# A change to a kernel

A Trainium2 kernel in raw Bass for eight cores. Each change is traced through the code before it is run; then its result is given, and at the end why.

## The inputs

From the reference program:

~~~python
kernel_name = 'mk_adaln_d1_jaxref_2048_075c8a'
~~~

The reference program's inputs, by name, type and shape, before any split over the cores:

~~~text
L0_attn_x: float32 [4, 2048, 2048]
L0_attn_wq: float32 [2048, 2048]
L0_attn_wk: float32 [2048, 2048]
L0_attn_wv: float32 [2048, 2048]
L0_attn_wo: float32 [2048, 2048]
L0_ffn_w1: float32 [8192, 2048]
L0_ffn_w2: float32 [8192, 2048]
L0_ffn_w3: float32 [2048, 8192]
L0_c: float32 [4, 2048]
L0_wmod: float32 [2048, 12288]
~~~

## The kernel

This version passes the check below. Parts that the changes do not touch are left out, as marked.

~~~python
import math
from contextlib import ExitStack
import numpy as np
import concourse.bass as bass
import concourse.mybir as mybir
from concourse.bass_utils import run_bass_kernel_spmd
F32 = mybir.dt.float32
BF16 = mybir.dt.bfloat16
AF = mybir.ActivationFunctionType
ALU = mybir.AluOpType
AX = mybir.AxisListType
B, T, D, NH, HD = 4, 2048, 2048, 16, 128
DFF = 8192
NKC = D // 128
NFC = DFF // 128
OWN = 1024
NTT = OWN // 128
SCALE_S = 1.0 / math.sqrt(HD)
MAGIC = 12582912.0
MODV = (2, 4, 3, 5)
TWO_PI = 2.0 * math.pi
CW1 = float(np.float32(TWO_PI))
# ... lines 23 to 25 left out
PI_HALF = float(np.float32(math.pi / 2))
PI_HALF_LO = float(np.float64(math.pi / 2) - np.float64(np.float32(math.pi / 2)))
PI_F = float(np.float32(math.pi))
NU = NH * NTT
# ... lines 30 to 56 left out
ITEMS = []
# ... lines 58 to 65 left out
INDEX = {it: n for n, it in enumerate(ITEMS)}
FREED = []
for n, it in enumerate(ITEMS):
    FREED.append(n // 2 + 1)
DONE = {it: n + 1 for it, n in INDEX.items()}
ROPE_ORDER = [n for n, it in enumerate(ITEMS) if it[0] in "KQ"]
ROPED = {ITEMS[n]: m for m, n in enumerate(ROPE_ORDER)}
PIECES = [("k", 0), ("q", 0)]
# ... lines 74 to 77 left out
PIECE = {pc: n for n, pc in enumerate(PIECES)}
def piece_item(n):
    kind, i = PIECES[n]
    return {"k": ("K", i, 3), "q": ("Q", i, 1), "m": ("M", i // 2, 0)}[kind]
def piece_done(n):
    return DONE[piece_item(n)]
UNIT_OF = {it: u for u in range(NU) for it in unit_items(u) if it}
PIECES_AT = {u: [n for n in range(5, len(PIECES))
                 if UNIT_OF.get(piece_item(n - 5), -1) + 1 == u] for u in range(NU)}
NABS = 128
def build(nc):
    x_d = nc.dram_tensor("x", [T, D], F32, kind="ExternalInput").ap()
    cvec_d = nc.dram_tensor("cvec", [128, NKC], F32, kind="ExternalInput").ap()
    pos_d = nc.dram_tensor("pos", [1, T], F32, kind="ExternalInput").ap()
    wmc_d = nc.dram_tensor("wmc", [8, 128, NKC, 512], F32, kind="ExternalInput").ap()
    wmr_d = nc.dram_tensor("wmr", [D, 4 * D], F32, kind="ExternalInput").ap()
    wq_d = nc.dram_tensor("wq", [NH, 128, NKC, 128], F32, kind="ExternalInput").ap()
    wk_d = nc.dram_tensor("wk", [NH, 128, NKC, 128], F32, kind="ExternalInput").ap()
    wv_d = nc.dram_tensor("wv", [4, 128, NKC, 512], F32, kind="ExternalInput").ap()
    wo_d = nc.dram_tensor("wo", [4, 128, NKC, 512], F32, kind="ExternalInput").ap()
    w1_d = nc.dram_tensor("w1", [NFC, 128, NKC * 128], F32, kind="ExternalInput").ap()
    w2_d = nc.dram_tensor("w2", [NFC, 128, NKC * 128], F32, kind="ExternalInput").ap()
    w3_d = nc.dram_tensor("w3", [4 * 16, 128, 4 * 512], F32, kind="ExternalInput").ap()
    out_d = nc.dram_tensor("out", [OWN, D], F32, kind="ExternalOutput").ap()
    y_d = nc.dram_tensor("yspill", [NH, 128, OWN], BF16, kind="Internal").ap()
    x2_d = nc.dram_tensor("x2spill", [OWN, D], F32, kind="Internal").ap()
    row_d = nc.dram_tensor("modrow", [4, D], F32, kind="Internal").ap()
# ... lines 105 to 109 left out
    def sb(name, shape, dtype, kb):
        return nc.alloc_sbuf_tensor_at(name, shape, dtype, offset=base + int(kb * 1024)).ap()
    idf = sb("idf", [128, 128], F32, 0)
    onf = sb("onf", [128, 128], F32, 0.5)
# ... lines 114 to 120 left out
    cst = sb("cst", [128, 4], F32, 4.09375)
    st = sb("st", [128, 24], F32, 4.125)
    mv = sb("mv", [128, 4], F32, 4.25)
# ... lines 124 to 128 left out
    tk = sb("tk", [128, 16], F32, 4.4375)
# ... lines 130 to 159 left out
    xres = sb("xres", [128, 2 * 2048], F32, 97)
    atmp = sb("atmp", [128, 1024], F32, 129)
    h2b = [sb("h2a", [128, 2048], F32, 181), sb("h2b", [128, 2048], F32, 69)]
    qtb = [sb("qta", [128, 2048], BF16, 77), sb("qtb", [128, 2048], BF16, 197)]
    gab = sb("gab", [128, 2048], F32, 189)
    cbb = sb("cbb", [128, 2048], F32, 165)
    sbb = sb("sbb", [128, 2048], F32, 173)
# ... lines 167 to 178 left out
    etmp = sb("etmp", [128, 2 * 512], F32, 153)
    xo = [sb("xoa%d" % i, [128, 512], F32, 157 + 2 * i) for i in range(4)]
    xo += [sb("xob%d" % i, [128, 512], F32, 197 + 2 * i) for i in range(4)]
    dg1 = sb("dg1", [128, 128], F32, 207)
    assert base + int(207.5 * 1024) <= nc.sbuf_top
    PA = nc.alloc_psum_tensor("PA", [128, 2048], F32).ap()
    PB = nc.alloc_psum_tensor("PB", [128, 1024], F32).ap()
    PC = nc.alloc_psum_tensor("PC", [128, 1024], F32).ap()
    stack = ExitStack()
    def sem(name):
        return stack.enter_context(nc.semaphore(name))
    def sems(name, n):
        return [sem("%s%d" % (name, i)) for i in range(n)]
# ... lines 192 to 194 left out
    ga_ld, cs_ld, gb_ld = sem("ga_ld"), sem("cs_ld"), sem("gb_ld")
    xr_ld, x2_st = sems("xr_ld", 2), sems("x2_st", 2)
# ... lines 197 to 201 left out
    v_max, v_bias, v_gate = sem("v_max"), sem("v_bias"), sem("v_gate")
    v_rec, v_norm, v_tc, v_row = sem("v_rec"), sem("v_norm"), sem("v_tc"), sem("v_row")
    v_ws, v_ev, v_x2, v_bn2, v_ag2 = sem("v_ws"), sem("v_ev"), sem("v_x2"), sem("v_bn2"), sem("v_ag2")
    v_rs2, v_cb, v_mx2, v_tk, v_q = sem("v_rs2"), sem("v_cb"), sem("v_mx2"), sem("v_tk"), sem("v_q")
    v_dg, v_du = sem("v_dg"), sem("v_du")
    v_t, v_tern, v_u1, v_h, v_mx = sem("v_t"), sem("v_tern"), sem("v_u1"), sem("v_h"), sem("v_mx")
    v_bd, v_qt, v_q3, v_acc, v_out = sem("v_bd"), sem("v_qt"), sem("v_q3"), sem("v_acc"), sem("v_out")
    a_rope, a_silu, a_std, a_ln, a_exp = (
        sem("a_rope"), sem("a_silu"), sem("a_std"), sem("a_ln"), sem("a_exp"))
    a_abs, a_std2, a_h2, a_sq2 = sem("a_abs"), sem("a_std2"), sem("a_h2"), sem("a_sq2")
    a_rt, a_qm, a_q12, a_mg, a_su, a_sqh, a_bd = (
        sem("a_rt"), sem("a_qm"), sem("a_q12"), sem("a_mg"), sem("a_su"), sem("a_sqh"), sem("a_bd"))
    p_sb, p_sq, p_init = sem("p_sb"), sem("p_sq"), sem("p_init")
    pe_mod, pe_ln, pe_g, pe_s, pe_t = (
        sem("pe_mod"), sem("pe_ln"), sem("pe_g"), sem("pe_s"), sem("pe_t"))
    pe_ws, pe_wo, pe_qt, pe_du, pe_f, pe_bd = (
        sem("pe_ws"), sem("pe_wo"), sem("pe_qt"), sem("pe_du"), sem("pe_f"), sem("pe_bd"))
    pe_f2, pe_acc = sem("pe_f2"), sem("pe_acc")
    def part(t, i, n):
        return t[:, i * n:(i + 1) * n]
    G = [part(PC, 0, 512), part(PC, 1, 512)]
    TB = [part(PB, 0, 512).bitcast(BF16), part(PB, 1, 512).bitcast(BF16)]
    LNB = [part(PA, i, 512).bitcast(BF16) for i in range(4)] + TB
# ... lines 225 to 229 left out
    ACC = [part(PA, i, 512) for i in range(4)] + [part(PB, i, 512) for i in range(2)] + G
# ... lines 231 to 234 left out
    LAST_PROJ = DONE[("Q", 15, 1)]
    mxt, amx, ainv, s3, dd, ms, rs3, m3 = [part(tok8, i, 8) for i in range(8)]
    def freed_for(items):
        need = [0, 0]
        for it in items:
            n = INDEX[it]
            need[n % 2] = max(need[n % 2], FREED[n])
        return need
    def chunk(n):
        return flat[n // 128][(n % 128) * 131072:(n % 128 + 1) * 131072].rearrange(
            "(p n) -> p n", p=128)
    def ring_of(tau, hf):
        return 3 * tau + hf if tau < 128 else 384 + 2 * (tau - 128) + hf
    def sync_program(e):
# ... lines 249 to 263 left out
        def load_abs(n):
            e.dma_start(out=part(absr, n % 4, 1024), in_=chunk(n)).then_inc(abs_ld[n % 4], 16)
# ... lines 266 to 296 left out
        e.wait_ge(pe_g, DONE[("AV", 63, 0)])
        e.dma_start(out=part(xres, 0, 2048), in_=x_d[0:128, :]).then_inc(xr_ld[0], 16)
        e.wait_ge(a_abs, NABS)
        e.wait_ge(v_abs, NABS)
        e.dma_start(out=cbb[:, :], in_=row_d[1:2, :].broadcast_to((128, D))).then_inc(cs_ld, 16)
        e.dma_start(out=sbb[:, :], in_=row_d[2:3, :].broadcast_to((128, D))).then_inc(cs_ld, 16)
        e.dma_start(out=part(xres, 1, 2048), in_=x_d[128:256, :]).then_inc(xr_ld[1], 16)
        for tt in range(NTT):
            e.wait_ge(v_x2, 2 * tt + 2)
            e.dma_start(out=x2_d[tt * 128:(tt + 1) * 128, :],
                        in_=part(xres, tt % 2, 2048)).then_inc(x2_st[tt % 2], 16)
            if tt + 2 < NTT:
                e.wait_ge(x2_st[tt % 2], 16 * (tt // 2 + 1))
                e.wait_ge(a_h2, tt + 1)
                e.dma_start(out=part(xres, tt % 2, 2048),
                            in_=x_d[(tt + 2) * 128:(tt + 3) * 128, :]).then_inc(xr_ld[tt % 2], 16)
        def slot_free(n):
            m = n - 4
            if m < 0:
                e.wait_ge(v_cb, 8)
                e.wait_ge(p_sb, 8)
            elif m < 384 and m % 3 == 2:
                e.wait_ge(a_abs, NABS + m // 3 + 1)
            elif m < 384:
                e.wait_ge(v_t, 2 * (m // 3) + m % 3 + 1)
            else:
                e.wait_ge(v_t, 256 + m - 384 + 1)
        def load_tile(tau):
            src = (w1_d, w2_d)[tau % 2][tau // 2] if tau < 128 else w3_d[tau - 128]
            for hf in range(2):
                n = ring_of(tau, hf)
                slot_free(n)
                e.dma_start(out=part(wld, n % 4, 1024),
                            in_=part(src, hf, 1024)).then_inc(w_ld[n % 4], 16)
            if tau < 128:
                n = 3 * tau + 2
                slot_free(n)
                e.dma_start(out=part(wld, n % 4, 1024),
                            in_=chunk(256 + tau)).then_inc(w_ld[n % 4], 16)
# ... lines 336 to 340 left out
        def load_x2(m):
            dgq, tt = m // 8, m % 8
            e.dma_start(out=xo[tt][:, :],
                        in_=x2_d[tt * 128:(tt + 1) * 128, dgq * 512:(dgq + 1) * 512]).then_inc(
                x2_ld[tt], 16)
        def store_out(m):
            dgq, tt = m // 8, m % 8
            e.wait_ge(v_out, m + 1)
            e.dma_start(out=out_d[tt * 128:(tt + 1) * 128, dgq * 512:(dgq + 1) * 512],
                        in_=xo[tt][:, :]).then_inc(out_st[tt], 16)
# ... lines 351 to 364 left out
        for tt in range(8):
            store_out(24 + tt)
        for tt in range(8):
            e.wait_ge(out_st[tt], 16 * 4)
    def gpsimd_program(e):
# ... lines 370 to 374 left out
        def load_piece(n):
            kind, i = PIECES[n]
            if n >= 5:
                e.wait_ge(pe_g, piece_done(n - 5))
            if kind == "m":
                v, kc = MODV[i // 16] - 2, i % 16
                src = wmr_d[kc * 128:(kc + 1) * 128, v * D:(v + 1) * D]
            else:
                src = (wk_d if kind == "k" else wq_d)[i].rearrange("p k n -> p (k n)")
            e.dma_start(out=part(wrg, n % 5, 2048), in_=src).then_inc(wr_ld[n % 5], 16)
        def load_wv(g):
            if g:
                e.wait_ge(pe_g, DONE[("V", g - 1, 15)])
            e.dma_start(out=wvb[:, :], in_=wv_d[g].rearrange("p k n -> p (k n)")).then_inc(wv_ld, 16)
        def load_wo(c):
            e.dma_start(out=wob[c][:, :],
                        in_=wo_d[c].rearrange("p k n -> p (k n)")).then_inc(wo_ld[c], 16)
        def rotate(kind, h, t):
# ... lines 393 to 409 left out
            e.tensor_tensor(out=dst[0:64, cs], in0=src[0:64, :], in1=rt2[:, :],
                            op=ALU.add).then_inc(p_kq)
        load_wv(0)
        for n in range(5):
# ... lines 414 to 431 left out
        e.wait_ge(pe_g, LAST_PROJ)
        load_wo(2)
        load_wo(3)
        e.wait_ge(cs_ld, 32)
        for tt in range(NTT):
            e.wait_ge(v_cb, tt + 1)
            e.tensor_tensor(out=h2b[tt % 2][:, :], in0=h2b[tt % 2][:, :], in1=sbb[:, :],
                            op=ALU.add).then_inc(p_sb)
        e.wait_ge(v_q, NTT)
        e.memset(sqacc[:, :], 0.0).then_inc(p_init)
        e.wait_ge(p_init, 1)
        for f in range(NFC):
            e.wait_ge(a_sqh, f + 1)
            if f:
                e.wait_ge(p_sq, f)
            e.tensor_tensor(out=sqacc[:, :], in0=sqacc[:, :], in1=ubuf[:, :],
                            op=ALU.add).then_inc(p_sq)
    def vector_program(e):
        e.memset(cst[:, 0:1], 1e-5)
        e.memset(cst[:, 1:2], 1e-6)
        e.memset(cst[:, 2:3], MAGIC)
        e.memset(tab[:, 3:4], 10000.0)
        e.memset(onf[:, :], 1.0).then_inc(v_const)
        hl2 = hl.rearrange("p (k t) -> p k t", t=2)
        e.wait_ge(a_silu, 1)
        e.tensor_copy(out=hl2[:, :, 0], in_=cvec[:, NKC:2 * NKC]).then_inc(v_hl)
        e.wait_ge(v_hl, 1)
        e.tensor_tensor(out=hl2[:, :, 1], in0=cvec[:, NKC:2 * NKC], in1=hl2[:, :, 0],
                        op=ALU.subtract).then_inc(v_hl)
        e.tensor_copy(out=smat.rearrange("p (k t) -> p k t", t=32),
                      in_=hl2[:, :, 0:1].broadcast_to((128, NKC, 32))).then_inc(v_hl)
        e.wait_ge(ld_small, 64)
        e.tensor_copy(out=idb[:, :], in_=idf[:, :]).then_inc(v_hl)
        e.wait_ge(a_rope, 6)
        for q in range(4):
# ... lines 467 to 474 left out
            e.tensor_scalar(out=rn[:, :], in0=ra[:, :], scalar1=R2PI, scalar2=MAGIC,
                            op0=ALU.mult, op1=ALU.add).then_inc(v_rope)
            e.wait_ge(v_rope, n + 2)
            e.tensor_scalar_add(out=rn[:, :], in0=rn[:, :], scalar1=-MAGIC).then_inc(v_rope)
            if q:
                e.wait_ge(a_rope, 6 + q)
            e.wait_ge(v_rope, n + 3)
            e.scalar_tensor_tensor(out=rr[:, :], in0=rn[:, :], scalar=-CW1, in1=ra[:, :],
                                   op0=ALU.mult, op1=ALU.add).then_inc(v_rope)
            for i, cw in enumerate((CW2, CW3)):
                e.wait_ge(v_rope, n + 4 + i)
                e.scalar_tensor_tensor(out=rr[:, :], in0=rn[:, :], scalar=-cw, in1=rr[:, :],
                                       op0=ALU.mult, op1=ALU.add).then_inc(v_rope)
            e.wait_ge(v_rope, n + 6)
            if tb == 0:
# ... lines 490 to 505 left out
        def ln_evict(m):
            tg, kp = m // 8, m % 8
            e.wait_ge(pe_ln, m + 1)
            for kc in (2 * kp, 2 * kp + 1):
                e.tensor_scalar(out=h_sb[:, kc * T + tg * 512:kc * T + (tg + 1) * 512],
                                in0=part(LNB[m % 6], kc % 2, 512), scalar1=modc[:, kc:kc + 1],
                                scalar2=modc[:, 16 + kc:17 + kc], op0=ALU.mult,
                                op1=ALU.add).then_inc(v_ln)
# ... lines 514 to 583 left out
        def unit_evict(it):
            if it and it[0] == "M":
                add_row(it[1])
        def copy_t(u):
            for hf in range(2):
                e.wait_ge(pe_t, 2 * u + hf + 1)
                e.tensor_copy(out=ptr4[:, 8 * hf:8 * hf + 8, u % 4 * 128:(u % 4 + 1) * 128],
                              in_=TB[hf].rearrange("p (k s) -> p k s", k=8)).then_inc(v_tc)
        def abs_sum(n):
            e.wait_ge(abs_ld[n % 4], 16 * (n // 4 + 1))
            e.tensor_reduce(out=accw[:, n:n + 1], in_=part(absr, n % 4, 1024), axis=AX.X,
                            op=ALU.add, apply_absolute_value=True).then_inc(v_abs)
        for u in range(NU):
            e.wait_ge(pe_s, u + 1)
            e.tensor_reduce(out=nm[:, u % 4:u % 4 + 1], in_=PA[:, :], axis=AX.X, op=ALU.max,
                            negate=True).then_inc(v_max)
            e.wait_ge(v_max, u + 1)
            e.tensor_scalar_mul(out=nm[:, 4 + u % 4:5 + u % 4], in0=nm[:, u % 4:u % 4 + 1],
# ... lines 602 to 614 left out
        copy_t(NU - 1)
        e.wait_ge(a_abs, NABS)
        e.wait_ge(v_abs, NABS)
        e.tensor_reduce(out=wss[:, 0:2], in_=accw[:, 0:256].rearrange("p (w n) -> p w n", w=2),
                        axis=AX.X, op=ALU.add).then_inc(v_ws)
        def residual(tt):
            xt = part(xres, tt % 2, 2048)
            e.wait_ge(xr_ld[tt % 2], 16 * (tt // 2 + 1))
            for c in range(2):
                e.wait_ge(pe_wo, 4 * tt + 2 * c + 2)
                if tt or c:
                    e.wait_ge(v_x2, 2 * tt + c)
                e.tensor_tensor(out=atmp[:, :], in0=part(PA, c, 1024), in1=part(gab, c, 1024),
                                op=ALU.mult).then_inc(v_ev)
                e.wait_ge(v_ev, 2 * tt + c + 1)
                e.tensor_tensor(out=part(xt, c, 1024), in0=part(xt, c, 1024), in1=atmp[:, :],
                                op=ALU.add).then_inc(v_x2)
            e.wait_ge(v_x2, 2 * tt + 2)
            if tt:
                e.wait_ge(v_ag2, tt)
            for c in range(4):
                i = e.bn_stats(out=st[:, c * 6:(c + 1) * 6], in_=part(xt, c, 512))
            i.then_inc(v_bn2)
            e.wait_ge(v_bn2, tt + 1)
            e.bn_aggr(out=mv[:, 0:2], in_=st[:, :]).then_inc(v_ag2)
        def token_scale(tt):
            n = 6 * tt
            e.wait_ge(p_sb, tt + 1)
            e.tensor_reduce(out=tk[:, 1:2], in_=h2b[tt % 2][:, :], axis=AX.X, op=ALU.max,
                            apply_absolute_value=True).then_inc(v_mx2)
            if tt == 0:
                e.wait_ge(pe_ws, 1)
                e.tensor_scalar(out=wsm[:, 0:2], in0=G[0][:, 0:2], scalar1=1.0 / (DFF * D),
                                scalar2=1e-5, op0=ALU.mult, op1=ALU.max).then_inc(v_ws)
                e.wait_ge(v_ws, 2)
                e.reciprocal(out=rws[:, 0:2], in_=wsm[:, 0:2]).then_inc(v_ws)
            e.wait_ge(a_rt, tt + 1)
            e.reciprocal(out=tk[:, 3:4], in_=tk[:, 2:3]).then_inc(v_tk)
            e.wait_ge(v_mx2, tt + 1)
            e.wait_ge(v_tk, n + 1)
            e.tensor_scalar(out=tk[:, 4:5], in0=tk[:, 1:2], scalar1=tk[:, 3:4], scalar2=1e-5,
                            op0=ALU.mult, op1=ALU.max).then_inc(v_tk)
            e.wait_ge(v_tk, n + 2)
            e.reciprocal(out=tk[:, 5:6], in_=tk[:, 4:5]).then_inc(v_tk)
            e.tensor_scalar(out=d1c[:, tt:tt + 1], in0=tk[:, 4:5], scalar1=wsm[:, 0:1],
                            scalar2=1.0 / 127.0, op0=ALU.mult, op1=ALU.mult).then_inc(v_tk)
            e.tensor_scalar(out=d2c[:, tt:tt + 1], in0=tk[:, 4:5], scalar1=wsm[:, 1:2],
                            scalar2=1.0 / 127.0, op0=ALU.mult, op1=ALU.mult).then_inc(v_tk)
            e.wait_ge(v_tk, n + 3)
            e.tensor_scalar(out=tk[:, 6:7], in0=tk[:, 5:6], scalar1=tk[:, 3:4], scalar2=127.0,
                            op0=ALU.mult, op1=ALU.mult).then_inc(v_tk)
        def quantise(tt):
            e.wait_ge(a_qm, tt + 1)
            e.tensor_scalar_add(out=qtb[tt % 2][:, :], in0=h2b[tt % 2][:, :],
                                scalar1=-MAGIC).then_inc(v_q)
            e.wait_ge(v_tk, 6 * tt + 4)
            if tt:
                e.wait_ge(pe_du, tt)
            e.tensor_scalar_mul(out=dg1[:, :], in0=idf[:, :],
                                scalar1=d1c[:, tt:tt + 1]).then_inc(v_dg)
        def put_du(tt):
            e.wait_ge(pe_du, tt + 1)
            e.tensor_copy(out=part(du1, tt, 128), in_=G[1][:, 0:128]).then_inc(v_du)
        e.wait_ge(ga_ld, 16)
        for tt in range(NTT + 1):
            if tt < NTT:
                residual(tt)
            if tt:
                token_scale(tt - 1)
            if tt < NTT:
                e.wait_ge(a_std2, tt + 1)
                if tt:
                    e.wait_ge(a_h2, tt)
                e.reciprocal(out=mv[:, 3:4], in_=mv[:, 2:3]).then_inc(v_rs2)
                e.wait_ge(v_rs2, 2 * tt + 1)
                e.tensor_scalar(out=tk[:, 0:1], in0=mv[:, 0:1], scalar1=mv[:, 3:4], scalar2=-1.0,
                                op0=ALU.mult, op1=ALU.mult).then_inc(v_rs2)
            if tt:
                quantise(tt - 1)
            if tt < NTT:
                if tt == 0:
                    e.wait_ge(cs_ld, 32)
                e.wait_ge(a_h2, tt + 1)
                e.tensor_tensor(out=h2b[tt % 2][:, :], in0=h2b[tt % 2][:, :], in1=cbb[:, :],
                                op=ALU.mult).then_inc(v_cb)
            if tt >= 2:
                put_du(tt - 2)
        put_du(NTT - 1)
        def make_tern(tau):
            if 3 <= tau < 131:
                e.wait_ge(pe_f, 2 * (tau - 3) + 2)
            elif tau >= 131 and tau % 16 == 2:
                e.wait_ge(pe_acc, 8 * ((tau - 131) // 16 + 1))
            elif tau >= 131:
                e.wait_ge(pe_f2, 15 * ((tau - 131) // 16) + (tau - 131) % 16 + 1)
            tn = part(tern, tau % 3, 2048)
            for hf in range(2):
                e.wait_ge(a_mg, 2 * tau + hf + 1)
                e.tensor_scalar(out=part(tn, hf, 1024), in0=part(wld, ring_of(tau, hf) % 4, 1024),
                                scalar1=MAGIC, scalar2=-1.0, op0=ALU.subtract,
                                op1=ALU.max).then_inc(v_t)
            e.wait_ge(v_t, 2 * tau + 2)
            e.tensor_scalar_min(out=tn, in0=tn, scalar1=1.0).then_inc(v_tern)
        def gate_mult(f):
# ... lines 719 to 723 left out
            if f:
                e.wait_ge(v_mx, 2 * f)
                e.tensor_tensor(out=mxb[:, :], in0=mxb[:, :], in1=part(hff, f, OWN),
                                op=ALU.max).then_inc(v_mx)
            else:
                e.tensor_copy(out=mxb[:, :], in_=part(hff, 0, OWN)).then_inc(v_mx)
            e.wait_ge(v_mx, 2 * f + 1)
            e.scalar_tensor_tensor(out=mxb[:, :], in0=part(hff, f, OWN), scalar=-1.0,
                                   in1=mxb[:, :], op0=ALU.mult, op1=ALU.max).then_inc(v_mx)
        make_tern(0)
        make_tern(1)
        e.wait_ge(v_du, NTT)
        for f in range(NFC):
            if f:
                gate_mult(f - 1)
            if f == NFC - 1:
                e.wait_ge(a_abs, NABS + 128)
                e.tensor_reduce(out=wss[:, 2:3], in_=accw[:, 256:384], axis=AX.X,
                                op=ALU.add).then_inc(v_ws)
                e.wait_ge(pe_ws, 2)
                e.tensor_scalar(out=wsm[:, 2:3], in0=PA[:, 0:1], scalar1=1.0 / (DFF * D),
                                scalar2=1e-5, op0=ALU.mult, op1=ALU.max).then_inc(v_ws)
                e.wait_ge(v_ws, 5)
                e.reciprocal(out=rws[:, 2:3], in_=wsm[:, 2:3]).then_inc(v_ws)
            make_tern(2 * f + 2)
            e.wait_ge(pe_f, 4 * f + 2)
            if f:
                e.wait_ge(p_sq, f)
            e.tensor_tensor(out=ubuf[:, :], in0=U1[f % 2], in1=du1[:, :],
                            op=ALU.mult).then_inc(v_u1)
# ... lines 754 to 756 left out
        e.tensor_reduce(out=mxt, in_=PA[:, 0:512].bitcast(BF16).rearrange("p (t n) -> p t n", t=8),
                        axis=AX.X, op=ALU.max, apply_absolute_value=True).then_inc(v_bd)
        e.wait_ge(v_bd, 1)
        e.tensor_tensor(out=mxt, in0=mxt, in1=d2c[:, :], op=ALU.mult).then_inc(v_bd)
        e.wait_ge(v_bd, 2)
        e.tensor_scalar_max(out=amx, in0=mxt, scalar1=1e-8).then_inc(v_bd)
        e.wait_ge(v_bd, 3)
        e.reciprocal(out=ainv, in_=amx).then_inc(v_bd)
        e.wait_ge(v_bd, 4)
        e.scalar_tensor_tensor(out=s3, in0=ainv, scalar=127.0, in1=d2c[:, :], op0=ALU.mult,
# ... lines 767 to 774 left out
        def quant3(k3):
            e.tensor_tensor(out=part(qt3, k3 % 2, 1024), in0=part(hff, k3, OWN), in1=sbc[:, :],
                            op=ALU.mult).then_inc(v_qt)
            e.wait_ge(v_qt, k3 + 1)
            e.tensor_scalar(out=part(hff, k3, OWN), in0=part(qt3, k3 % 2, 1024), scalar1=MAGIC,
                            scalar2=MAGIC, op0=ALU.add, op1=ALU.subtract).then_inc(v_q3)
        def out_scale():
            e.tensor_tensor(out=dd, in0=d2c[:, :], in1=d2c[:, :], op=ALU.mult).then_inc(v_bd)
            e.wait_ge(pe_bd, 3)
            e.wait_ge(v_bd, 8)
            e.scalar_tensor_tensor(out=ms, in0=PB[:, 0:8], scalar=1.0 / DFF, in1=dd, op0=ALU.mult,
                                   op1=ALU.mult).then_inc(v_bd)
        def out_scale2():
            e.wait_ge(a_bd, 1)
            e.reciprocal(out=rs3, in_=ms).then_inc(v_bd)
            e.wait_ge(v_bd, 10)
            e.tensor_tensor(out=m3, in0=mxt, in1=rs3, op=ALU.mult).then_inc(v_bd)
            e.wait_ge(v_bd, 11)
            e.tensor_scalar(out=m3, in0=m3, scalar1=1e-5, scalar2=1.0 / 127.0, op0=ALU.max,
                            op1=ALU.mult).then_inc(v_bd)
            e.wait_ge(v_bd, 12)
            e.tensor_scalar_mul(out=m3, in0=m3, scalar1=wsm[:, 2:3]).then_inc(v_bd)
            e.wait_ge(v_bd, 13)
            e.wait_ge(gb_ld, 16)
        def finish(m):
            dgq, tt = m // 8, m % 8
            e.wait_ge(pe_acc, m + 1)
            e.scalar_tensor_tensor(out=part(etmp, m % 2, 512), in0=ACC[tt], scalar=m3[:, tt:tt + 1],
                                   in1=part(gbb, dgq, 512), op0=ALU.mult,
                                   op1=ALU.mult).then_inc(v_acc)
            e.wait_ge(x2_ld[tt], 16 * (dgq + 1))
            e.wait_ge(v_acc, m + 1)
            e.tensor_tensor(out=xo[tt][:, :], in0=xo[tt][:, :], in1=part(etmp, m % 2, 512),
                            op=ALU.add).then_inc(v_out)
# ... lines 809 to 821 left out
    def scalar_program(e):
# ... lines 823 to 840 left out
        def ln_std(t):
            e.wait_ge(v_ag, t + 1)
            e.activation(out=mv[:, 2:3], in_=mv[:, 1:2], func=AF.Sqrt,
                         bias=cst[:, 0:1]).then_inc(a_std)
        def ln_evict(m):
            tg, kp = m // 8, m % 8
            e.wait_ge(pe_ln, m + 1)
            for kc in (2 * kp, 2 * kp + 1):
                e.activation(out=h_sb[:, kc * T + tg * 512:kc * T + (tg + 1) * 512],
                             in_=part(LNB[m % 6], kc % 2, 512), func=AF.Identity,
                             scale=modc[:, kc:kc + 1], bias=modc[:, 16 + kc:17 + kc]).then_inc(a_ln)
        def evict(it):
            if it is None or it[0] == "M":
                return
            n = INDEX[it]
            ps = G[n % 2]
            e.wait_ge(pe_g, n + 1)
            if it[0] in "KQ":
                m = ROPED[it]
                if m >= 2:
                    e.wait_ge(p_kq, m - 1)
                e.activation(out=raw[m % 2][:, :], in_=ps[:, :],
                             func=AF.Identity).then_inc(g_free[n % 2])
            elif it[0] == "V":
                _, g, t = it
                e.activation(out=part(part(vsb, g % 2, NKC * 512), t, 512), in_=ps[:, :],
                             func=AF.Identity).then_inc(g_free[n % 2])
            else:
                p = it[1]
                if p < 60:
                    if p >= 2:
                        e.wait_ge(y_st[p % 2], 16 * (p // 2))
                    dst = part(yst, p % 2, 256)
                else:
                    dst = part(part(ysb, 15, OWN), p - 60, 256)
                e.activation(out=dst, in_=ps[:, 0:256], func=AF.Identity).then_inc(g_free[n % 2])
        for t in range(4):
            ln_std(t)
# ... lines 879 to 892 left out
        def abs_sum(n, buf, ld, cnt):
            e.wait_ge(ld, cnt)
            e.activation(out=buf, in_=buf, func=AF.Abs, accum_out=accw[:, n:n + 1]).then_inc(a_abs)
        for u in range(NU):
            if u:
# ... lines 898 to 905 left out
            n = 2 * u
            abs_sum(n, part(absr, n % 4, 1024), abs_ld[n % 4], 16 * (n // 4 + 1))
        evict(("AV", 63, 0))
        def norm2(tt):
            e.wait_ge(v_rs2, 2 * tt + 2)
            if tt >= 2:
                e.wait_ge(v_q, tt - 1)
            e.activation(out=h2b[tt % 2][:, :], in_=part(xres, tt % 2, 2048), func=AF.Identity,
                         scale=mv[:, 3:4], bias=tk[:, 0:1]).then_inc(a_h2)
        def square2(tt):
            e.wait_ge(p_sb, tt + 1)
            if tt >= 2:
                e.wait_ge(pe_qt, 2 * tt - 2)
            e.activation(out=qtb[tt % 2][:, :], in_=h2b[tt % 2][:, :], func=AF.Square,
                         accum_out=tk[:, 7:8]).then_inc(a_sq2)
            e.wait_ge(a_sq2, tt + 1)
            e.activation(out=tk[:, 2:3], in_=tk[:, 7:8], func=AF.Sqrt, scale=1.0 / D,
                         bias=cst[:, 1:2]).then_inc(a_rt)
        def scale2(tt):
            e.wait_ge(v_tk, 6 * tt + 6)
            e.activation(out=h2b[tt % 2][:, :], in_=h2b[tt % 2][:, :], func=AF.Identity,
                         scale=tk[:, 6:7], bias=cst[:, 2:3]).then_inc(a_qm)
        def copy_q(tt):
            for hf in range(2):
                e.wait_ge(pe_qt, 2 * tt + hf + 1)
                e.activation(out=q123[:, 8 * hf:8 * hf + 8, tt * 128:(tt + 1) * 128],
                             in_=TB[hf].rearrange("p (k s) -> p k s", k=8),
                             func=AF.Identity).then_inc(a_q12)
        for tt in range(NTT + 1):
            if tt:
                square2(tt - 1)
            if tt < NTT:
                e.wait_ge(v_ag2, tt + 1)
                e.activation(out=mv[:, 2:3], in_=mv[:, 1:2], func=AF.Sqrt,
                             bias=cst[:, 0:1]).then_inc(a_std2)
            if tt:
                scale2(tt - 1)
            if tt < NTT:
                norm2(tt)
            if tt >= 2:
                copy_q(tt - 2)
        copy_q(NTT - 1)
        def round_w(tau):
            col = tau % 2 if tau < 128 else 2
            if tau == 0:
                e.wait_ge(v_ws, 3)
            elif tau == 128:
                e.wait_ge(v_ws, 6)
            for hf in range(2):
                n = ring_of(tau, hf)
                e.wait_ge(w_ld[n % 4], 16 * (n // 4 + 1))
                e.activation(out=part(wld, n % 4, 1024), in_=part(wld, n % 4, 1024),
                             func=AF.Identity, scale=rws[:, col:col + 1],
                             bias=cst[:, 2:3]).then_inc(a_mg)
            if tau < 128:
                n = 3 * tau + 2
                abs_sum(256 + tau, part(wld, n % 4, 1024), w_ld[n % 4], 16 * (n // 4 + 1))
        def square_h(f):
            e.wait_ge(v_h, f + 1)
            e.activation(out=ubuf[:, :], in_=part(hff, f, OWN), func=AF.Square).then_inc(a_sqh)
        round_w(0)
        round_w(1)
        for f in range(NFC):
# ... lines 969 to 971 left out
            e.wait_ge(v_u1, f + 1)
            e.activation(out=ubuf[:, :], in_=ubuf[:, :], func=AF.Silu).then_inc(a_su)
            round_w(2 * f + 3)
        square_h(NFC - 1)
        round_w(130)
        round_w(131)
        e.wait_ge(v_bd, 9)
        e.activation(out=ms, in_=ms, func=AF.Sqrt, bias=cst[:, 1:2]).then_inc(a_bd)
        for tau in range(132, 192):
            round_w(tau)
    def tensor_program(e):
# ... lines 983 to 1007 left out
        def bank_wait(n):
            if n >= 2:
                e.wait_ge(g_free[n % 2], FREED[n - 2])
# ... lines 1011 to 1028 left out
        def weigh_values(p):
            n, h = INDEX[("AV", p, 0)], p // 4
            vs = part(vsb, (h // 4) % 2, NKC * 512)
            bank_wait(n)
            if p % 16 == 0:
                for b, cnt in enumerate(freed_for([("V", h // 4, t) for t in range(16)])):
                    e.wait_ge(g_free[b], cnt)
            e.wait_ge(v_tc, 4 * p + 4)
            for kk in range(NKC):
                i = e.matmul(G[n % 2][:, 0:256],
                             vs[:, kk * 512 + (h % 4) * 128:kk * 512 + (h % 4 + 1) * 128],
                             ptr[:, kk * 512 + (p % 2) * 256:kk * 512 + (p % 2 + 1) * 256],
                             start=(kk == 0), stop=(kk == NKC - 1))
            i.then_inc(pe_g)
        def mod_rows(i):
            n = INDEX[("M", i, 0)]
            bank_wait(n)
            for r in range(2):
                pc = PIECE[("m", 2 * i + r)]
                kc = (2 * i + r) % 16
                e.wait_ge(wr_ld[pc % 5], 16 * (pc // 5 + 1))
                for j in range(4):
                    ins = e.matmul(G[n % 2][32 * j:32 * j + 32, :], part(smat, kc, 32),
                                   part(part(wrg, pc % 5, 2048), j, 512),
                                   start=(r == 0), stop=(r == 1))
            ins.then_inc(pe_g)
        def item(it):
            if it is None:
                return
            if it[0] == "AV":
                weigh_values(it[1])
            elif it[0] == "M":
                mod_rows(it[1])
            else:
                project(*it)
        def scores(u):
            h, i = u // 8, u % 8
            if i == 0:
                e.wait_ge(p_kq, 6 * (h + 1))
            if u:
                e.wait_ge(a_exp, u)
            for kb in range(4):
                ins = e.matmul(part(PA, kb, 512), part(part(qsb, h % 2, OWN), i, 128),
                               part(part(ksb, h % 2, T), kb, 512), start=True, stop=True)
            ins.then_inc(pe_s)
        def transpose_p(u):
            e.wait_ge(v_norm, u + 1)
            for hf in range(2):
                if u:
                    e.wait_ge(v_tc, 2 * u - 1 + hf)
                for j in range(8):
                    i = e.matmul(part(TB[hf], j, 128), part(part(pex, u % 2, 2048), 8 * hf + j, 128),
                                 idb[:, :], is_transpose=True)
                i.then_inc(pe_t)
# ... lines 1083 to 1099 left out
        transpose_p(NU - 1)
        weigh_values(63)
        def transpose_q(tt):
            e.wait_ge(v_q, tt + 1)
            for hf in range(2):
                if tt:
                    e.wait_ge(a_q12, 2 * tt - 1 + hf)
                for j in range(8):
                    i = e.matmul(part(TB[hf], j, 128), part(qtb[tt % 2], 8 * hf + j, 128),
                                 idb[:, :], is_transpose=True)
                i.then_inc(pe_qt)
            e.wait_ge(v_dg, tt + 1)
            if tt:
                e.wait_ge(v_du, tt)
            e.matmul(G[1][:, 0:128], onf[:, :], dg1[:, :], start=True, stop=True).then_inc(pe_du)
        e.wait_ge(y_ld, 16)
        for b, cnt in enumerate(freed_for([("AV", p, 0) for p in range(60, 64)])):
            e.wait_ge(g_free[b], cnt)
        e.wait_ge(a_exp, NU)
        for tt in range(NTT):
            for c in range(4):
                if tt == 0:
                    e.wait_ge(wo_ld[c], 16)
                else:
                    e.wait_ge(v_ev, 2 * tt - 1 + c // 2)
                for kc in range(NKC):
                    i = e.matmul(part(PA, c, 512),
                                 ysb[:, kc * OWN + tt * 128:kc * OWN + (tt + 1) * 128],
                                 part(wob[c], kc, 512), start=(kc == 0), stop=(kc == NKC - 1))
                i.then_inc(pe_wo)
                if tt == 0 and c == 1:
                    e.wait_ge(v_ws, 1)
                    e.matmul(G[0][:, 0:2], onf[:, :], wss[:, 0:2], start=True,
                             stop=True).then_inc(pe_ws)
                if tt >= 2 and c == 1:
                    transpose_q(tt - 2)
        transpose_q(NTT - 2)
        transpose_q(NTT - 1)
        e.wait_ge(a_q12, 16)
        e.wait_ge(v_ev, 16)
        e.wait_ge(v_du, NTT)
        for f in range(NFC):
            for w, us in enumerate((U1, U2)):
# ... lines 1143 to 1152 left out
                if f == NFC - 1 and w == 0:
                    e.wait_ge(v_h, NFC - 1)
                    e.wait_ge(v_ws, 4)
                    e.matmul(PA[:, 0:1], onf[:, :], wss[:, 2:3], start=True,
                             stop=True).then_inc(pe_ws)
        e.wait_ge(v_mx, 2 * NFC)
        e.wait_ge(v_ws, 5)
        for tt in range(8):
# ... lines 1161 to 1168 left out
        for tt in range(8):
# ... lines 1170 to 1196 left out
def _host_prep(inputs, b, half):
    x = np.asarray(inputs["L0_attn_x"][b])
    own = half * OWN
    pos = (np.arange(T) + own) % T
    c = np.asarray(inputs["L0_c"][b])
    return {"x": np.ascontiguousarray(x[pos]).astype(np.float32),
            "cvec": np.ascontiguousarray(c.reshape(NKC, 128).T).astype(np.float32),
            "pos": pos.astype(np.float32).reshape(1, T)}
def _til(w, no, ni):
    return np.ascontiguousarray(
        np.asarray(w).reshape(no // 128, 128, ni // 128, 128).transpose(0, 3, 2, 1)
    ).astype(np.float32)
def _wide(w):
    return np.ascontiguousarray(
        np.asarray(w).T.reshape(NKC, 128, 4, 512).transpose(2, 1, 0, 3)).astype(np.float32)
# ... lines 1212 to 1247 left out
~~~

## The check

Each version is built for the chip and then run in the instruction-level simulator with its race detector on. The run must end, and the outputs must be finite and agree with the reference within bounds. A version can fail by a data race, a semaphore race, a deadlock, NaN or inf, wrong values, a read of memory that it has not written, or a refusal by the build. The simulator fills memory that was never written with NaN and refuses most reads of bytes that still belong to an earlier tile.

## Change 1, to the kernel above

~~~diff
--- before.py
+++ after.py
@@ -179,7 +179,7 @@
     etmp = sb("etmp", [128, 2 * 512], F32, 153)
     xo = [sb("xoa%d" % i, [128, 512], F32, 157 + 2 * i) for i in range(4)]
     xo += [sb("xob%d" % i, [128, 512], F32, 197 + 2 * i) for i in range(4)]
-    dg1 = sb("dg1", [128, 128], F32, 207)
+    dg1 = [sb("dg1a", [128, 128], F32, 207), sb("dg1b", [128, 128], F32, 205)]
     assert base + int(207.5 * 1024) <= nc.sbuf_top
     PA = nc.alloc_psum_tensor("PA", [128, 2048], F32).ap()
     PB = nc.alloc_psum_tensor("PB", [128, 1024], F32).ap()
@@ -202,16 +202,16 @@
     v_max, v_bias, v_gate = sem("v_max"), sem("v_bias"), sem("v_gate")
     v_rec, v_norm, v_tc, v_row = sem("v_rec"), sem("v_norm"), sem("v_tc"), sem("v_row")
     v_ws, v_ev, v_x2, v_bn2, v_ag2 = sem("v_ws"), sem("v_ev"), sem("v_x2"), sem("v_bn2"), sem("v_ag2")
-    v_rs2, v_cb, v_mx2, v_tk, v_q = sem("v_rs2"), sem("v_cb"), sem("v_mx2"), sem("v_tk"), sem("v_q")
+    v_rs2, v_h2, v_mx2, v_tk = sem("v_rs2"), sem("v_h2"), sem("v_mx2"), sem("v_tk")
     v_dg, v_du = sem("v_dg"), sem("v_du")
     v_t, v_tern, v_u1, v_h, v_mx = sem("v_t"), sem("v_tern"), sem("v_u1"), sem("v_h"), sem("v_mx")
     v_bd, v_qt, v_q3, v_acc, v_out = sem("v_bd"), sem("v_qt"), sem("v_q3"), sem("v_acc"), sem("v_out")
     a_rope, a_silu, a_std, a_ln, a_exp = (
         sem("a_rope"), sem("a_silu"), sem("a_std"), sem("a_ln"), sem("a_exp"))
-    a_abs, a_std2, a_h2, a_sq2 = sem("a_abs"), sem("a_std2"), sem("a_h2"), sem("a_sq2")
+    a_abs, a_std2, a_qs, a_sq2 = sem("a_abs"), sem("a_std2"), sem("a_qs"), sem("a_sq2")
     a_rt, a_qm, a_q12, a_mg, a_su, a_sqh, a_bd = (
         sem("a_rt"), sem("a_qm"), sem("a_q12"), sem("a_mg"), sem("a_su"), sem("a_sqh"), sem("a_bd"))
-    p_sb, p_sq, p_init = sem("p_sb"), sem("p_sq"), sem("p_init")
+    p_sq, p_init = sem("p_sq"), sem("p_init")
     pe_mod, pe_ln, pe_g, pe_s, pe_t = (
         sem("pe_mod"), sem("pe_ln"), sem("pe_g"), sem("pe_s"), sem("pe_t"))
     pe_ws, pe_wo, pe_qt, pe_du, pe_f, pe_bd = (
@@ -307,14 +307,13 @@
                         in_=part(xres, tt % 2, 2048)).then_inc(x2_st[tt % 2], 16)
             if tt + 2 < NTT:
                 e.wait_ge(x2_st[tt % 2], 16 * (tt // 2 + 1))
-                e.wait_ge(a_h2, tt + 1)
+                e.wait_ge(v_h2, 2 * tt + 1)
                 e.dma_start(out=part(xres, tt % 2, 2048),
                             in_=x_d[(tt + 2) * 128:(tt + 3) * 128, :]).then_inc(xr_ld[tt % 2], 16)
         def slot_free(n):
             m = n - 4
             if m < 0:
-                e.wait_ge(v_cb, 8)
-                e.wait_ge(p_sb, 8)
+                e.wait_ge(v_h2, 2 * NTT)
             elif m < 384 and m % 3 == 2:
                 e.wait_ge(a_abs, NABS + m // 3 + 1)
             elif m < 384:
@@ -432,12 +431,7 @@
         e.wait_ge(pe_g, LAST_PROJ)
         load_wo(2)
         load_wo(3)
-        e.wait_ge(cs_ld, 32)
-        for tt in range(NTT):
-            e.wait_ge(v_cb, tt + 1)
-            e.tensor_tensor(out=h2b[tt % 2][:, :], in0=h2b[tt % 2][:, :], in1=sbb[:, :],
-                            op=ALU.add).then_inc(p_sb)
-        e.wait_ge(v_q, NTT)
+        e.wait_ge(a_qs, NTT)
         e.memset(sqacc[:, :], 0.0).then_inc(p_init)
         e.wait_ge(p_init, 1)
         for f in range(NFC):
@@ -450,6 +444,7 @@
         e.memset(cst[:, 0:1], 1e-5)
         e.memset(cst[:, 1:2], 1e-6)
         e.memset(cst[:, 2:3], MAGIC)
+        e.memset(cst[:, 3:4], -MAGIC)
         e.memset(tab[:, 3:4], 10000.0)
         e.memset(onf[:, :], 1.0).then_inc(v_const)
         hl2 = hl.rearrange("p (k t) -> p k t", t=2)
@@ -617,31 +612,50 @@
         e.wait_ge(v_abs, NABS)
         e.tensor_reduce(out=wss[:, 0:2], in_=accw[:, 0:256].rearrange("p (w n) -> p w n", w=2),
                         axis=AX.X, op=ALU.add).then_inc(v_ws)
-        def residual(tt):
+        def residual(tt, c):
             xt = part(xres, tt % 2, 2048)
-            e.wait_ge(xr_ld[tt % 2], 16 * (tt // 2 + 1))
-            for c in range(2):
-                e.wait_ge(pe_wo, 4 * tt + 2 * c + 2)
-                if tt or c:
-                    e.wait_ge(v_x2, 2 * tt + c)
-                e.tensor_tensor(out=atmp[:, :], in0=part(PA, c, 1024), in1=part(gab, c, 1024),
-                                op=ALU.mult).then_inc(v_ev)
-                e.wait_ge(v_ev, 2 * tt + c + 1)
-                e.tensor_tensor(out=part(xt, c, 1024), in0=part(xt, c, 1024), in1=atmp[:, :],
-                                op=ALU.add).then_inc(v_x2)
+            if c == 0:
+                e.wait_ge(xr_ld[tt % 2], 16 * (tt // 2 + 1))
+            e.wait_ge(pe_wo, 4 * tt + 2 * c + 2)
+            if tt or c:
+                e.wait_ge(v_x2, 2 * tt + c)
+            e.tensor_tensor(out=atmp[:, :], in0=part(PA, c, 1024), in1=part(gab, c, 1024),
+                            op=ALU.mult).then_inc(v_ev)
+            e.wait_ge(v_ev, 2 * tt + c + 1)
+            e.tensor_tensor(out=part(xt, c, 1024), in0=part(xt, c, 1024), in1=atmp[:, :],
+                            op=ALU.add).then_inc(v_x2)
+        def stats2(tt):
+            xt = part(xres, tt % 2, 2048)
             e.wait_ge(v_x2, 2 * tt + 2)
             if tt:
-                e.wait_ge(v_ag2, tt)
+                e.wait_ge(v_h2, 2 * tt)
             for c in range(4):
                 i = e.bn_stats(out=st[:, c * 6:(c + 1) * 6], in_=part(xt, c, 512))
             i.then_inc(v_bn2)
             e.wait_ge(v_bn2, tt + 1)
             e.bn_aggr(out=mv[:, 0:2], in_=st[:, :]).then_inc(v_ag2)
+        def modulate(tt):
+            h2 = h2b[tt % 2][:, :]
+            if tt == 0:
+                e.wait_ge(cs_ld, 32)
+            if tt >= 2:
+                e.wait_ge(a_qs, tt - 1)
+            e.wait_ge(v_ag2, tt + 1)
+            e.scalar_tensor_tensor(out=h2, in0=part(xres, tt % 2, 2048), scalar=mv[:, 0:1],
+                                   in1=cbb[:, :], op0=ALU.subtract, op1=ALU.mult).then_inc(v_h2)
+            e.wait_ge(a_std2, tt + 1)
+            e.reciprocal(out=mv[:, 3:4], in_=mv[:, 2:3]).then_inc(v_rs2)
+            e.wait_ge(v_rs2, tt + 1)
+            e.wait_ge(v_h2, 2 * tt + 1)
+            e.scalar_tensor_tensor(out=h2, in0=h2, scalar=mv[:, 3:4], in1=sbb[:, :],
+                                   op0=ALU.mult, op1=ALU.add).then_inc(v_h2)
+            e.wait_ge(v_h2, 2 * tt + 2)
+            if tt:
+                e.wait_ge(v_tk, 6 * tt)
+            e.tensor_reduce(out=tk[:, 1:2], in_=h2, axis=AX.X, op=ALU.max,
+                            apply_absolute_value=True).then_inc(v_mx2)
         def token_scale(tt):
             n = 6 * tt
-            e.wait_ge(p_sb, tt + 1)
-            e.tensor_reduce(out=tk[:, 1:2], in_=h2b[tt % 2][:, :], axis=AX.X, op=ALU.max,
-                            apply_absolute_value=True).then_inc(v_mx2)
             if tt == 0:
                 e.wait_ge(pe_ws, 1)
                 e.tensor_scalar(out=wsm[:, 0:2], in0=G[0][:, 0:2], scalar1=1.0 / (DFF * D),
@@ -656,21 +670,19 @@
                             op0=ALU.mult, op1=ALU.max).then_inc(v_tk)
             e.wait_ge(v_tk, n + 2)
             e.reciprocal(out=tk[:, 5:6], in_=tk[:, 4:5]).then_inc(v_tk)
+            if tt:
+                e.wait_ge(a_qm, tt)
+            e.wait_ge(v_tk, n + 3)
+            e.tensor_scalar(out=tk[:, 6:7], in0=tk[:, 5:6], scalar1=tk[:, 3:4], scalar2=127.0,
+                            op0=ALU.mult, op1=ALU.mult).then_inc(v_tk)
             e.tensor_scalar(out=d1c[:, tt:tt + 1], in0=tk[:, 4:5], scalar1=wsm[:, 0:1],
                             scalar2=1.0 / 127.0, op0=ALU.mult, op1=ALU.mult).then_inc(v_tk)
             e.tensor_scalar(out=d2c[:, tt:tt + 1], in0=tk[:, 4:5], scalar1=wsm[:, 1:2],
                             scalar2=1.0 / 127.0, op0=ALU.mult, op1=ALU.mult).then_inc(v_tk)
-            e.wait_ge(v_tk, n + 3)
-            e.tensor_scalar(out=tk[:, 6:7], in0=tk[:, 5:6], scalar1=tk[:, 3:4], scalar2=127.0,
-                            op0=ALU.mult, op1=ALU.mult).then_inc(v_tk)
-        def quantise(tt):
-            e.wait_ge(a_qm, tt + 1)
-            e.tensor_scalar_add(out=qtb[tt % 2][:, :], in0=h2b[tt % 2][:, :],
-                                scalar1=-MAGIC).then_inc(v_q)
-            e.wait_ge(v_tk, 6 * tt + 4)
-            if tt:
-                e.wait_ge(pe_du, tt)
-            e.tensor_scalar_mul(out=dg1[:, :], in0=idf[:, :],
+            if tt >= 2:
+                e.wait_ge(pe_du, tt - 1)
+            e.wait_ge(v_tk, n + 5)
+            e.tensor_scalar_mul(out=dg1[tt % 2][:, :], in0=idf[:, :],
                                 scalar1=d1c[:, tt:tt + 1]).then_inc(v_dg)
         def put_du(tt):
             e.wait_ge(pe_du, tt + 1)
@@ -678,28 +690,15 @@
         e.wait_ge(ga_ld, 16)
         for tt in range(NTT + 1):
             if tt < NTT:
-                residual(tt)
+                residual(tt, 0)
             if tt:
                 token_scale(tt - 1)
             if tt < NTT:
-                e.wait_ge(a_std2, tt + 1)
-                if tt:
-                    e.wait_ge(a_h2, tt)
-                e.reciprocal(out=mv[:, 3:4], in_=mv[:, 2:3]).then_inc(v_rs2)
-                e.wait_ge(v_rs2, 2 * tt + 1)
-                e.tensor_scalar(out=tk[:, 0:1], in0=mv[:, 0:1], scalar1=mv[:, 3:4], scalar2=-1.0,
-                                op0=ALU.mult, op1=ALU.mult).then_inc(v_rs2)
-            if tt:
-                quantise(tt - 1)
-            if tt < NTT:
-                if tt == 0:
-                    e.wait_ge(cs_ld, 32)
-                e.wait_ge(a_h2, tt + 1)
-                e.tensor_tensor(out=h2b[tt % 2][:, :], in0=h2b[tt % 2][:, :], in1=cbb[:, :],
-                                op=ALU.mult).then_inc(v_cb)
+                residual(tt, 1)
+                stats2(tt)
+                modulate(tt)
             if tt >= 2:
                 put_du(tt - 2)
-        put_du(NTT - 1)
         def make_tern(tau):
             if 3 <= tau < 131:
                 e.wait_ge(pe_f, 2 * (tau - 3) + 2)
@@ -730,7 +729,9 @@
             e.wait_ge(v_mx, 2 * f + 1)
             e.scalar_tensor_tensor(out=mxb[:, :], in0=part(hff, f, OWN), scalar=-1.0,
                                    in1=mxb[:, :], op0=ALU.mult, op1=ALU.max).then_inc(v_mx)
+        e.wait_ge(a_qs, NTT)
         make_tern(0)
+        put_du(NTT - 1)
         make_tern(1)
         e.wait_ge(v_du, NTT)
         for f in range(NFC):
@@ -906,14 +907,8 @@
             n = 2 * u
             abs_sum(n, part(absr, n % 4, 1024), abs_ld[n % 4], 16 * (n // 4 + 1))
         evict(("AV", 63, 0))
-        def norm2(tt):
-            e.wait_ge(v_rs2, 2 * tt + 2)
-            if tt >= 2:
-                e.wait_ge(v_q, tt - 1)
-            e.activation(out=h2b[tt % 2][:, :], in_=part(xres, tt % 2, 2048), func=AF.Identity,
-                         scale=mv[:, 3:4], bias=tk[:, 0:1]).then_inc(a_h2)
         def square2(tt):
-            e.wait_ge(p_sb, tt + 1)
+            e.wait_ge(v_h2, 2 * tt + 2)
             if tt >= 2:
                 e.wait_ge(pe_qt, 2 * tt - 2)
             e.activation(out=qtb[tt % 2][:, :], in_=h2b[tt % 2][:, :], func=AF.Square,
@@ -921,10 +916,13 @@
             e.wait_ge(a_sq2, tt + 1)
             e.activation(out=tk[:, 2:3], in_=tk[:, 7:8], func=AF.Sqrt, scale=1.0 / D,
                          bias=cst[:, 1:2]).then_inc(a_rt)
-        def scale2(tt):
-            e.wait_ge(v_tk, 6 * tt + 6)
+        def quantise(tt):
+            e.wait_ge(v_tk, 6 * tt + 4)
             e.activation(out=h2b[tt % 2][:, :], in_=h2b[tt % 2][:, :], func=AF.Identity,
                          scale=tk[:, 6:7], bias=cst[:, 2:3]).then_inc(a_qm)
+            e.wait_ge(a_qm, tt + 1)
+            e.activation(out=qtb[tt % 2][:, :], in_=h2b[tt % 2][:, :], func=AF.Identity,
+                         bias=cst[:, 3:4]).then_inc(a_qs)
         def copy_q(tt):
             for hf in range(2):
                 e.wait_ge(pe_qt, 2 * tt + hf + 1)
@@ -933,17 +931,14 @@
                              func=AF.Identity).then_inc(a_q12)
         for tt in range(NTT + 1):
             if tt:
-                square2(tt - 1)
+                quantise(tt - 1)
+            if tt >= 2:
+                copy_q(tt - 2)
             if tt < NTT:
                 e.wait_ge(v_ag2, tt + 1)
                 e.activation(out=mv[:, 2:3], in_=mv[:, 1:2], func=AF.Sqrt,
                              bias=cst[:, 0:1]).then_inc(a_std2)
-            if tt:
-                scale2(tt - 1)
-            if tt < NTT:
-                norm2(tt)
-            if tt >= 2:
-                copy_q(tt - 2)
+                square2(tt)
         copy_q(NTT - 1)
         def round_w(tau):
             col = tau % 2 if tau < 128 else 2
@@ -1100,7 +1095,7 @@
         transpose_p(NU - 1)
         weigh_values(63)
         def transpose_q(tt):
-            e.wait_ge(v_q, tt + 1)
+            e.wait_ge(a_qs, tt + 1)
             for hf in range(2):
                 if tt:
                     e.wait_ge(a_q12, 2 * tt - 1 + hf)
@@ -1111,7 +1106,7 @@
             e.wait_ge(v_dg, tt + 1)
             if tt:
                 e.wait_ge(v_du, tt)
-            e.matmul(G[1][:, 0:128], onf[:, :], dg1[:, :], start=True, stop=True).then_inc(pe_du)
+            e.matmul(G[1][:, 0:128], onf[:, :], dg1[tt % 2][:, :], start=True, stop=True).then_inc(pe_du)
         e.wait_ge(y_ld, 16)
         for b, cnt in enumerate(freed_for([("AV", p, 0) for p in range(60, 64)])):
             e.wait_ge(g_free[b], cnt)
@@ -1131,7 +1126,7 @@
                     e.wait_ge(v_ws, 1)
                     e.matmul(G[0][:, 0:2], onf[:, :], wss[:, 0:2], start=True,
                              stop=True).then_inc(pe_ws)
-                if tt >= 2 and c == 1:
+                if tt >= 2 and c == 3:
                     transpose_q(tt - 2)
         transpose_q(NTT - 2)
         transpose_q(NTT - 1)
~~~

### Trace

1. Hunks in order.
- `dg1` becomes a pair at 207 and 205 KiB.
- Semaphores `v_cb`, `v_q`, `a_h2`, `p_sb` go; `v_h2`, `a_qs` come.
- Sync: the x reload waits `v_h2` 2tt+1; `slot_free` waits `v_h2` 16.
- GpSimd: the `sbb` add is gone; the `sqacc` memset waits `a_qs` 8.
- Vector start: `cst[:, 3:4]` gets `-MAGIC`.
- Vector: `residual(tt, c)` is split; `stats2` and `modulate` are new; `token_scale` is reordered and writes `dg1[tt % 2]`; `put_du(7)` follows `make_tern(0)`.
- Scalar: `norm2` is gone; `quantise` writes `qtb`; the loop order changes.
- Tensor: `transpose_q` waits `a_qs`, reads `dg1[tt % 2]`, and moves to c == 3.

2. Is `cst[:, 3:4]` in bounds and written before use? `cst` starts at byte 4192 and is 16 bytes per partition; `st` starts at 4224. The memset precedes the `onf` memset that increments `v_const`, on the same in-order engine, as do columns 0 to 2. Independently, the first Scalar use in `quantise(0)` follows `v_tk` 4, a much later Vector increment. Closed.

3. Is the arithmetic preserved? The old result was (x·r − mean·r)·cbb + sbb. The new one is `ALU.subtract, op1=ALU.mult`: (x − mean)·cbb, then `op0=ALU.mult, op1=ALU.add`: times r plus sbb. These agree up to rounding. `quantise` keeps `scale=tk[:, 6:7], bias=cst[:, 2:3]`, stores fp32, then adds −12582912, which is exact for a rounded integer of magnitude near 127; bf16 holds it exactly. The operands are [128, 1] scalars and SBUF tensors starting at partition 0, so no quadrant differs between the two inputs. Closed.

4. Does `h2b` get written while older work still uses its bytes? Formerly Scalar wrote it first, now Vector does. `modulate(0)` follows `residual(0, 1)`, which waits `pe_wo` 4. PE reached that after `y_ld` 16, the `g_free` counts for AV 60 to 63, `a_exp` 128 and all four `wo_ld`. Vector itself waited `a_abs` and `v_abs` 128. Thus Scalar's evictions, PE's attention reads and the abs sums are behind it. `cs_ld` 32 covers both `cbb` and `sbb`.
For tt=2, `a_qs` 1 means `quantise(0)` has finished both reading and writing `h2b[0]`. For tt=7, `a_qs` 6 covers `quantise(5)`. The max reduction of tt−2 is covered by `e.wait_ge(v_mx2, tt + 1)` in `token_scale`. Closed.

5. Are `mv` and `st` safe? `stats2(tt)` waits `v_h2` 2tt, so both multiplies of tt−1 have read `mv` columns 0 and 3. Column 1 was read by Scalar's Sqrt, and Vector waited `a_std2` tt in `modulate(tt-1)`. `st` was read by `bn_aggr`, waited through `v_ag2` tt there. Scalar overwrites column 2 only after `v_ag2` tt+1, and that aggregate was issued after Vector waited `v_rs2` tt, so the old reciprocal is done. `v_rs2` now rises once per tile and its wait is tt+1: 1, 2, … 8. Closed.

6. Do the six `v_tk` counts still mean the right thing? Order within a tile: tk3 is 1, tk4 is 2, tk5 is 3, tk6 is 4, d1c is 5, d2c is 6. `quantise(tt)` waits 6tt+4, which is tk6; the diagonal waits n+5, which is d1c. The tk6 overwrite waits `a_qm` tt, so `quantise(tt-1)` has read it. tk1 is overwritten after `v_tk` 6tt. tk2 is rewritten by `square2(tt)` after `quantise(tt-1)` waited 6(tt−1)+4, past the reciprocal. The last d2c, count 48, has no direct wait; but the later diagonal's `v_dg` 8 leads to `pe_du` 8, awaited by Vector in `put_du(7)`. The Trainium skill's VectorE page says the next operation starts after the pipe empties, apart from a result's visibility; here the intervening diagonal and waits separate the later d2c readers. Closed.

7. Is `qtb` overwritten under PE? `square2(2)` waits `pe_qt` 2, the two halves of `transpose_q(0)`; for 7 it waits 12, those of tile 5. `quantise(tt)` follows `square2(tt)` on Scalar after `a_sq2` tt+1, and PE waits `a_qs` tt+1. For `dg1`, `token_scale(2)` waits `pe_du` 1, and `token_scale(7)` waits 6, the prior readers of the same slot. Closed.

8. Can the four engines cycle?
- First trip: Vector `residual(0, ·)`, `stats2(0)` gives `v_ag2` 1; Scalar Sqrt gives `a_std2` 1; `modulate(0)` gives `v_h2` 2; `square2(0)` gives `a_rt` 1. Vector then runs `residual(1, 0)` on `pe_wo` 6 (PE needed `v_ev` 1), and `token_scale(0)` on `pe_ws` 1 gives `v_tk` 4, so `quantise(0)` gives `a_qs` 1.
- Trip tt=4: PE completes c=0..3 on `v_ev` 7 and 8, from Vector trip 3, before `transpose_q(2)`. That needs `a_qs` 3 (Scalar trip 3), `a_q12` 3 and 4 (`copy_q(1)`, Scalar trip 3), `v_dg` 3 and `v_du` 2 (Vector trip 3). Scalar trip 4 does `quantise(3)` on `v_tk` 22, from `token_scale(3)` before `residual(4, 1)`, then `copy_q(2)` on `pe_qt` 6. Vector's `put_du(2)` needs `pe_du` 3 from this PE trip.
- End: `token_scale(7)` gives `v_tk` 46, `quantise(7)` gives `a_qs` 8, `copy_q(6)` gives `a_q12` 14, `put_du(6)` gives `v_du` 7. `transpose_q(7)` needs 13 and 14, 8, 8 and 7: all met.
No cycle.

9. Does `make_tern(0)` before `put_du(7)` deadlock or overwrite early? It waits `a_mg`, from `round_w(0)` after `copy_q(7)` on Scalar, which waits `pe_qt` 16. That PE work needs only `v_du` 7 at most. So it proceeds, and the transposes have finished reading `qtb` before `tern` is written. `a_qs` 8 also closes Scalar's `h2b` reads. `put_du(7)` then gives `v_du` 8 for PE.

10. DMA and GpSimd reuse. The x reload follows the store's `x2_st` and `v_h2` 2tt+1, the last `xres` reader; `bn_stats` precedes it through `v_ag2`. `slot_free` at 16 covers the last reads of `cbb` and `sbb`, formerly `v_cb` 8 and `p_sb` 8. `sqacc` after `a_qs` 8 implies `v_tk` 46, hence `v_mx2` 8 and all `h2b` readers done. Closed.

11. Does 205 KiB collide? `dg1b` spans 205 to 205.5; `xob` 3 ends at 205 and `dg1a` begins at 207. Other allocations at 205 to 207 are in omitted lines and cannot be judged, as are any omitted uses of removed semaphore names.

12. PSUM: `G[1]` is rewritten only after `v_du`, and TB only after `a_q12`. `PA` pairs are guarded by `v_ev`. The move to c == 3 changes none of these counts.

13. No fault follows from the printed lines. The riskiest new access is Vector's write of `h2b`, closed by `e.wait_ge(a_qs, tt - 1)` and, for the first tiles, by the `pe_wo` chain. The remaining doubt is an unseen tenant of 205 KiB. The forecast is a pass.

Verdict before the run: it passes the check (chance of passing: 85 in 100).

### Result

The version passed the check. It also gave the right result on a Trainium2 chip.

## Why change 1 passed

A near version deadlocked:

~~~text
DeadlockException: Deadlock detected!
simulate(): machine quiescent with 5 timeline(s) still parked — deadlock:
  Core 0: PE waits for ACT, ACT waits for PE.
  Core 0: PE is stuck at I-19628 (EventSemaphore, just before kernel.py:1105): a_q12 (Sem207) is 0 and must be >= 1. ACT I-9798 (Activation, kernel.py:930) would add 1, but comes 5 instructions after I-9793, where ACT is stuck; 15 more instructions would add to it.
  Core 0: ACT is stuck at I-9793 (EventSemaphore, just before kernel.py:915): pe_qt (Sem221) is 2 and must be >= 4. PE I-19636 (Matmult, kernel.py:1105) would add 1, but comes 8 instructions after I-19628, where PE is stuck; 13 more instructions would add to it.
[cut]
~~~

From that version to this one:

~~~diff
--- before.py
+++ after.py
@@ -698,7 +698,6 @@
                 stats2(tt)
                 modulate(tt)
-            if tt >= 3:
-                put_du(tt - 3)
-        put_du(NTT - 2)
+            if tt >= 2:
+                put_du(tt - 2)
         def make_tern(tau):
             if 3 <= tau < 131:
@@ -934,4 +933,6 @@
             if tt:
                 quantise(tt - 1)
+            if tt >= 2:
+                copy_q(tt - 2)
             if tt < NTT:
                 e.wait_ge(v_ag2, tt + 1)
@@ -939,7 +940,4 @@
                              bias=cst[:, 0:1]).then_inc(a_std2)
                 square2(tt)
-            if tt >= 3:
-                copy_q(tt - 3)
-        copy_q(NTT - 2)
         copy_q(NTT - 1)
         def round_w(tau):
~~~

The place easiest to break is the ring between Scalar and PE. `square2(tt)` overwrites a `qtb` slot and waits `pe_qt` 2tt−2, that is, both halves of `transpose_q(tt-2)`. That transpose waits `e.wait_ge(a_q12, 2 * tt - 1 + hf)`, so it needs `copy_q(tt-3)`. The copy must therefore stand earlier on Scalar than `square2(tt)`.

Here `copy_q(tt - 2)` precedes `square2(tt)` in each trip, so `copy_q(tt-3)` was issued one trip sooner. In trip 3, `square2(3)` needs `pe_qt` 4; `transpose_q(1)` needs `a_q12` 1 and 2, which `copy_q(0)` gives in trip 2.

The near version issued `copy_q(tt - 3)` after `square2(tt)`. In trip 3 ACT parks on `pe_qt`, 2 where 4 is needed, while PE parks on `a_q12`, 0 where 1 is needed. The activation that would add it, I-9798, stands behind ACT's wait at I-9793. The message names both waits, so the pair is certain.

The rule comes from the code's waits plus in-order issue, which the message shows. The `put_du` move does not close this ring: `put_du(0)` in Vector trip 3 needs `a_std2` 4, which Scalar issues before `square2(3)`. The near version with only that move undone was not run.

The trace in hindsight. The forecast was right. Step 8 decided it: it places `copy_q(1)` in Scalar trip 3 and has `copy_q(2)` wait `pe_qt` 6 in trip 4, the same count that `square2(4)` needs next. Step 7 lists the `square2` waits, but as overwrite guards; their edge in the ring is not spelled out in step 8.



Step 11's doubt about the bytes from 205 to 205.5 KiB rested on left-out allocations; the simulator found no fault there, and the chip gave the right result. Steps 9 and 10 also lean on unprinted placements of `tern` and `sqacc`; the run found no fault there.

To carry over. When a change reorders work on one engine of a two-engine buffer ring, write each wait as the peer item it needs, and check that the item's own prerequisite stands earlier on the waiting engine. Here `square2(tt)` needed `copy_q(tt-3)` issued before it.
